# A change to a kernel

A Trainium2 kernel in raw Bass. Each change is traced through the code before it is run; then its result is given, and at the end why.

## The inputs

From the reference program:

~~~python
kernel_name = 'mk_flamingo_gated_d4_seqx_r8_1d4021'
~~~

The reference program's inputs, by name, type and shape:

~~~text
x: float32 [8, 256, 128]
ctx_1024: float32 [8, 256, 128]
mask_BxS2_if0: int32 [8, 256]
g_xattn: float32 [4]
g_ffn: float32 [4]
L0_ffn_ew: float32 [6, 3]
L0_ffn_act_w: float32 [6]
L0_ffn_We: float32 [20, 128, 128]
L0_ffn_be: float32 [20, 128]
L0_ffn_Wq: float32 [6, 128, 128]
L0_ffn_Wk: float32 [6, 128, 128]
L0_ffn_Wv: float32 [6, 128, 128]
L0_ffn_Wo: float32 [6, 128, 128]
L0_ffn_ln_g: float32 [128]
L0_ffn_ln_b: float32 [128]
L1_xattn_ln_gamma: float32 [128]
L1_xattn_ln_beta: float32 [128]
L1_xattn_w_q: float32 [128, 1024]
L1_xattn_w_kv: float32 [128, 2048]
L1_xattn_w_out: float32 [1024, 128]
L1_xattn_b_out: float32 [128]
L1_xattn_gate: float32 [1]
L1_ffn_clip_x: float32 [1]
L1_ffn_clip_down: float32 [1]
L1_ffn_w_gate: float32 [352, 128]
L1_ffn_w_up: float32 [352, 128]
L1_ffn_w_down: float32 [128, 352]
L2_xattn_W: float32 [128, 128]
L2_xattn_b: float32 [128]
L2_ffn_w1: float32 [512, 128]
L2_ffn_b1: float32 [512]
L2_ffn_w2: float32 [128, 512]
L2_ffn_b2: float32 [128]
L3_xattn_Wq: float32 [128, 128]
L3_xattn_bq: float32 [128]
L3_xattn_Wk: float32 [128, 128]
L3_xattn_bk: float32 [128]
L3_xattn_Wv: float32 [128, 128]
L3_xattn_bv: float32 [128]
L3_xattn_Wo: float32 [128, 128]
L3_xattn_bo: float32 [128]
L3_ffn_r1_w: float32 [64, 134]
L3_ffn_r1_b: float32 [64]
L3_ffn_r2_w: float32 [32, 64]
L3_ffn_w_up: float32 [32, 512, 128]
L3_ffn_w_down: float32 [32, 128, 256]
L3_ffn_a_up: float32 [16, 256, 128]
L3_ffn_a_down: float32 [16, 128, 128]
~~~

## The kernel

This version passes the check below. Parts that the changes do not touch are left out, as marked.

~~~python
from contextlib import ExitStack
import numpy as np
import concourse.bass as bass
from concourse import mybir
from concourse.alu_op_type import AluOpType as ALU
F32 = mybir.dt.float32
BF16 = mybir.dt.bfloat16
F32R = mybir.dt.float32r
U32 = mybir.dt.uint32
I32 = mybir.dt.int32
ACT = mybir.ActivationFunctionType
AX = mybir.AxisListType.X
RMAX = bass.bass_isa.ReduceOp.max
ds = bass.ds
P = 128
B, S, D = 8, 256, 128
NT = B * S // P
MASKED = -1.0e30
ROUND = 12582912.0
SLOT, PAD, TOP = 64, 3, 63
WARM = 10
class Flow:
    def __init__(self, name, dh, causal, units, node=False, padded=False):
        self.name, self.dh, self.causal, self.units = name, dh, causal, units
        self.node, self.padded = node, padded
        self.H = D // dh
        self.blocks = self.H // 2
        self.half = self.blocks // 2
        self.step = SLOT // dh
        self.pairs, self.outs = self.H // 2, self.H // 8
        self.copies = 6 + padded
        self.ring = 4 if node else 3
        self.turns = (5, 6, 7) if node else (5,)
        self.scale = float(dh) ** -0.5
# ... lines 35 to 106 left out
def flamingo(nc, T, out):
    with ExitStack() as ctx:
# ... lines 109 to 111 left out
        def sem(name):
            if name not in sems:
                sems[name] = ctx.enter_context(nc.semaphore(name))
            return sems[name]
        banks = ctx.enter_context(nc.psum_tensor("bank", [P, 8, 512], F32))
        bank = [banks[:, i, :] for i in range(8)]
        bank16 = [b.bitcast(BF16) for b in bank]
        ident = sb("ident", [P, P])
        identb = sb("identb", [P, P], BF16)
# ... lines 121 to 123 left out
        ones = sb("ones", [P, P])
        gates = sb("gates", [P, 8])
        X = sb("X", [P, NT, D])
        Qf = sb("Qf", [P, NT, D])
# ... lines 128 to 130 left out
        O = sb("O", [P, NT, D])
# ... lines 132 to 166 left out
        full = {"A": sem("full_act"), "D": sem("full_dve")}
        evac = {"A": sem("evac_act"), "D": sem("evac_dve")}
# ... lines 169 to 176 left out
        class Seat:
            def __init__(self, eng, chain=None):
                self.eng, self.chain = eng, chain
                self.links = 0
                self.barriers = 0
                self.uses = []
                self.emptied = {"A": 0, "D": 0}
                self.n = {}
            def count(self, name, k=1):
                self.n[name] = self.n.get(name, 0) + k
                return self.n[name]
            def link(self, ins):
                self.links += 1
                ins.then_inc(self.chain, 1)
                self.eng.wait_ge(self.chain, self.links)
            def barrier(self):
                self.barriers += 1
                self.eng.drain().then_inc(stage_done, 1)
                self.eng.wait_ge(stage_done, 5 * self.barriers)
            def settle(self):
                for who in "AD":
                    if self.emptied[who]:
                        self.eng.wait_ge(evac[who], self.emptied[who])
            def follow(self):
                for who in "AD":
                    past = [c for w, c in self.uses[:-3] if w == who]
                    if past:
                        self.eng.wait_ge(evac[who], past[-1])
# ... lines 205 to 209 left out
            def fill(self, who):
                j = self.next_bank(who)
                if j >= 8:
                    w, c = self.uses[j - 8]
                    self.eng.wait_ge(evac[w], c)
                return j % 8
            def take(self, who, me):
                j = self.next_bank(who)
                if who != me:
                    return None
                self.eng.wait_ge(full[me], self.emptied[me])
                return j % 8
        def rstd_dve(v, var, n, eps, scale):
# ... lines 223 to 225 left out
            d.drain().then_inc(ln_ask, 1)
            d.wait_ge(ln_answer, v.count("ln"))
# ... lines 228 to 233 left out
        def rstd_act(a, n):
            a.eng.wait_ge(ln_ask, a.count("ln"))
            a.eng.activation(st2[:, 0:n], st2[:, 0:n], ACT.Sqrt).then_inc(ln_answer, 1)
        def bc(ap, shape):
            return ap.to_broadcast(shape)
# ... lines 239 to 299 left out
        def flow_pool(g, L, base):
            e = g.eng
            for kind, u, j in L.events():
                if kind == "C":
                    if u >= 2:
                        e.wait_ge(L.stk_full, u - 1)
                    for k, src in enumerate((Qf, Kf)):
                        for t in range(2):
                            e.tensor_copy(L.permuted(L.order[:, u % 2, k, t, :], out=True),
                                          L.permuted(src[:, 2 * u + t, :])).then_inc(L.parts_in, 1)
# ... lines 310 to 320 left out
                elif kind == "S" and L.node:
# ... lines 322 to 326 left out
                    for k in range(2):
                        node = nodes[:, NODES[c][k][1], n * S:(n + 1) * S]
                        hi, lo = parts[:, u % 2, k, 0], parts[:, u % 2, k, 1]
                        e.tensor_copy(hi, node).then_inc(L.parts_in, 1)
                        e.wait_ge(L.parts_in, 4 * u + 2 * k + 1)
                        e.tensor_tensor(lo, node, hi.bitcast(F32), ALU.subtract).then_inc(L.parts_in, 1)
        def flow_pe(p, L, base):
# ... lines 334 to 357 left out
            def mask_a(g):
                if g > Pb + 1:
                    pe.wait_ge(max_done, g - 1)
                for t in range(2):
                    o = t * S + t * P
                    for x in range(2):
                        pe.matmul(bank[L.first(g - Pb) + x][:, o:o + P], identb[:, :], cmask[:, 0, :], start=(t == 0), stop=False,
                                  skip_group_check=True)
            for kind, u, j in L.events():
# ... lines 367 to 369 left out
                if kind == "W":
                    b = turning(kind, u, j)
                    pe.wait_ge(wd_in, 2 * u + 2)
                    for k in range(3):
                        e_ = NODES[u][k][0]
                        w = wd[:, k, :] if k < 2 else Wn[:, 2, u, :]
                        pe.matmul(b[:, k * P:(k + 1) * P], WeT[:, e_, :], w, start=True, stop=True,
                                  skip_group_check=True)
                        last = pe.matmul(b[:, 3 * P + k:3 * P + k + 1], w, beT[:, e_:e_ + 1], start=True, stop=True,
                                         skip_group_check=True)
# ... lines 380 to 388 left out
                elif kind == "S":
# ... lines 390 to 393 left out
                    for k in range(2):
                        hi, lo = parts[:, u % 2, k, 0], parts[:, u % 2, k, 1]
# ... lines 396 to 489 left out
        def flow_act(a, L, base):
# ... lines 491 to 493 left out
            for kind, u, j in L.events():
                g = Pb + L.pairs * u + j
                c, n = u // B, u % B
                if kind == "B":
# ... lines 498 to 501 left out
                    act.activation(Pp[:, g % 4, :, 0:w], banks[:, 2:4, 0:w], ACT.Exp,
                                   scale=L.scale).then_inc(exp_done, 1)
# ... lines 504 to 533 left out
                elif kind == "W":
                    b = bank[place[kind, u, j]]
                    act.wait_ge(w_full, u + 1)
                    for k in range(2):
                        last = act.activation(wst[:, u % 2, k, 0, :], b[:, k * P:(k + 1) * P], ACT.Identity,
                                              scale=ew[:, 3 * u + k:3 * u + k + 1])
                    last.then_inc(w_hi, 1)
        def flow_dve(v, L, base):
# ... lines 542 to 544 left out
            for kind, u, j in L.events():
                g = Pb + L.pairs * u + j
                c, n = u // B, u % B
                if kind == "A":
# ... lines 549 to 551 left out
                    A = banks[:, L.first(j):L.first(j) + 2, :]
                    if L.causal:
                        d.tensor_reduce(m[:, :, 0], A[:, :, 0:P], AX, ALU.max)
                        d.tensor_reduce(m[:, :, 1], A[:, :, S:2 * S], AX, ALU.max).then_inc(max_done, 1)
                    else:
                        d.tensor_reduce(m, A.rearrange("p h (t k) -> p h t k", t=2),
                                        AX, ALU.max).then_inc(max_done, 1)
# ... lines 559 to 576 left out
                elif kind == "R":
# ... lines 578 to 583 left out
                    d.reciprocal(R, o[:, :, :, L.dh:L.dh + 1]).then_inc(norm_done, 1)
                    d.wait_ge(norm_done, 2 * q + 1)
                    y = O[:, 2 * n:2 * n + 2, 8 * L.dh * j:8 * L.dh * (j + 1)]
                    d.tensor_tensor(y.rearrange("p t (x d) -> p t x d", d=L.dh), o[:, :, :, 0:L.dh],
                                    bc(R, [P, 2, 8, L.dh]), ALU.mult).then_inc(norm_done, 1)
# ... lines 589 to 603 left out
        def setup_sp(s):
            e = s.eng
            e.dma_start(X[:], x_rows).then_inc(dma_in, 16)
            e.dma_start(ident[:], T["c_ident"]).then_inc(dma_in, 16)
# ... lines 608 to 617 left out
        def setup_dve(v):
            v.eng.wait_ge(dma_in, 16 * v.count("in", N_IN))
# ... lines 620 to 622 left out
        def setup_act(a):
            a.eng.wait_ge(dma_in, 16 * a.count("in", N_IN))
            a.eng.activation(gates[:], gates[:], ACT.Tanh)
            a.barrier()
        def loaded(seat, n):
            seat.eng.wait_ge(dma_in, 16 * seat.count("in", n))
# ... lines 629 to 645 left out
        def l0x_sp(s):
# ... lines 647 to 653 left out
            def rows_out(b):
                e.wait_ge(norm_done, 2 * L0.outs * (b + 1))
                for j in range(2):
                    e.dma_start(T["s_heads"][b, :, j * P:(j + 1) * P, :].rearrange("h r d -> r h d"),
                                O[:, 2 * b + j, :].rearrange("p (h d) -> p h d", d=8)).then_inc(dma_out, 16)
            flow_sp(s, L0, bases[0], rows_out)
            e.wait_ge(dma_out, 16 * s.count("out", 2 * B))
# ... lines 661 to 675 left out
        def l0x_dve(v):
# ... lines 677 to 682 left out
            d.tensor_reduce(st1[:], xs, AX, ALU.add).then_inc(mean_ask, 1)
# ... lines 684 to 686 left out
            d.tensor_reduce(st1[:], sq, AX, ALU.add).then_inc(mean_ask, 1)
# ... lines 688 to 715 left out
        def transposes_pe(p, src, who="ADAD"):
# ... lines 717 to 722 left out
        def cols_pe(p, weight, srcT, who="ADAD"):
# ... lines 724 to 728 left out
        def rows_pe(p, srcT, weight, who="ADAD"):
# ... lines 730 to 737 left out
        def empty(seat, me, put, who="ADAD"):
            for c, w in enumerate(who):
                b = seat.take(w, me)
                if b is not None:
                    put(c, bank[b][:, :]).then_inc(evac[me], 1)
# ... lines 743 to 745 left out
                return seat.eng.copy(o, b) if me == "A" else seat.eng.tensor_copy(o, b)
# ... lines 747 to 758 left out
                return seat.eng.copy(o, i) if me == "A" else seat.eng.tensor_copy(o, i)
# ... lines 760 to 782 left out
        for c in range(6):
            nsrc = min(c + 1, 5)
            src = c - nsrc
# ... lines 786 to 789 left out
        def l0f_sp(s):
# ... lines 791 to 802 left out
            for dst, src in loads:
                e.dma_start(dst, src).then_inc(dma_in, 16)
# ... lines 805 to 923 left out
        def l1x_sp(s):
            e = s.eng
            for dst, src in ((w_q[:], T["L1_xattn_w_q"]), (w_kv[:], T["L1_xattn_w_kv"]),
# ... lines 927 to 931 left out
                e.dma_start(dst, src).then_inc(dma_in, 16)
# ... lines 933 to 954 left out
        def l1x_pe(p):
# ... lines 956 to 960 left out
            for kind, u, j in order1():
                g = 4 * u + j
                b, r = u // 2, u % 2
                if kind == "P":
# ... lines 965 to 969 left out
                    pe.matmul(bank[5][:, S:2 * S], w_kv[:, w], ctxA[:, b * S:(b + 1) * S],
                              start=True, stop=True, skip_group_check=True).then_inc(p_full, 1)
# ... lines 972 to 981 left out
                elif kind == "A":
# ... lines 983 to 985 left out
                    for t in range(2):
                        for x in range(2):
                            y = qk_hi[64 * x:64 * x + 64, r, j]
                            last = pe.matmul(bank[x][:, t * S:(t + 1) * S], y[:, t * P:(t + 1) * P], y[:, S:2 * S],
                                             start=(t == 0), stop=True, skip_group_check=True)
                    last.then_inc(l1_sm, 1)
                elif kind == "N":
# ... lines 993 to 996 left out
                    for t in range(2):
                        last = pe.transpose(bank16[6][:, t * P:(t + 1) * P], NM[:, t], identb[:, :])
                    last.then_inc(nm_full, 1)
                elif kind == "B":
# ... lines 1001 to 1005 left out
                    for t in range(2):
                        k = slice(S + t * P, S + (t + 1) * P)
                        for f in range(4):
                            for x in range(2):
                                rs = slice(64 * x, 64 * x + 64)
                                hi, lo = qk_hi[rs, r, j], qk_lo[rs, r, j]
                                w, m = ((hi[:, k], hi[:, 0:S]), (hi[:, k], lo[:, 0:S]), (lo[:, k], hi[:, 0:S]),
                                        (Esel[rs, 2 * j + x, :], NMT[rs, :]))[f]
                                last = pe.matmul(bank[2 + x][:, t * S:(t + 1) * S], w, m, start=(t == 0 and f == 0),
                                                 stop=(f == 3), skip_group_check=True)
                    last.then_inc(l1_st, 1)
                elif kind == "W":
# ... lines 1018 to 1023 left out
                    for k in range(2):
                        for x in range(2):
                            pe.matmul(y[64 * x:64 * x + 64, 0:S], Vr[:, u % 8, k, 2 * j + x, :],
                                      Pp[:, g % 4, x, k * S:(k + 1) * S], start=(k == 0), stop=(k == 1),
                                      skip_group_check=True)
                    pe.wait_ge(key_sum, g + 1)
                    for x in range(2):
                        last = pe.matmul(y[64 * x:64 * x + 64, S:2 * S], ones[:, 0:64], Psum[:, g % 2, x, :],
                                         start=True, stop=True, skip_group_check=True)
                    last.then_inc(l1_pv, 1)
                elif kind == "E":
# ... lines 1035 to 1037 left out
                    for c in range(8):
                        last = pe.matmul(bank[6][:, 0:S], w_out[:, c, :], AnT[:, u % 2, c, :], start=(c == 0),
                                         stop=(c == 7), skip_group_check=True)
                    last.then_inc(eo_full, 1)
                elif kind == "T":
                    pe.wait_ge(eo_copy, u + 1)
                    for t in range(2):
                        last = pe.transpose(bank[6][:, S + t * P:S + (t + 1) * P], outT[:, t * P:(t + 1) * P],
                                            ident[:, :])
                    last.then_inc(et_full, 1)
            p.barrier()
        def l1x_act(a):
# ... lines 1050 to 1055 left out
            empty(a, "A", put_affine(a, "A", xnT, gb[:, 0:1], gb[:, 1:2]))
            for kind, u, j in order1():
# ... lines 1058 to 1064 left out
                elif kind == "B":
# ... lines 1066 to 1068 left out
                    act.activation(Pp[:, g % 4], banks[:, 2:4, :], ACT.Exp,
                                   scale=float(DH1) ** -0.5).then_inc(l1_exp, 1)
# ... lines 1071 to 1074 left out
        def l1x_dve(v):
            d = v.eng
            ln_dve(v, X, Qf, 1e-5)
            ln_dve(v, Qf, Qf, 1e-5)
            loaded(v, 8)
            v.barrier()
            empty(v, "D", put_affine(v, "D", xnT, gb[:, 0:1], gb[:, 1:2]))
            v.link(d.tensor_tensor(g1[:], g1[:], gates[:, 1:2], ALU.mult))
            v.link(d.tensor_scalar(brow[:], brow[:], g1[:, 0:1], None, ALU.mult))
            v.link(d.tensor_tensor(X[:], X[:], bc(brow[:].unsqueeze(1), [P, NT, D]), ALU.add))
            for kind, u, j in order1():
                g = 4 * u + j
                b, r = u // 2, u % 2
                m = Mx[:, :, 8 * r:8 * r + 8]
                if kind == "P":
                    d.wait_ge(hi_done, g + 1)
                    d.tensor_tensor(qk_lo[:, r, j, :], bank[5], qk_hi[:, r, j, :].bitcast(F32),
                                    ALU.subtract).then_inc(lo_done, 1)
                elif kind == "A":
                    d.wait_ge(l1_sm, g + 1)
                    d.tensor_reduce(m[:, :, 2 * j:2 * j + 2].rearrange("p t h -> p h t"),
                                    banks[:, 0:2, :].rearrange("p h (t k) -> p h t k", t=2),
                                    AX, ALU.max).then_inc(l1_max, 1)
                    if j == 3:
                        d.wait_ge(l1_max, g + 1)
                        if u > 0:
                            d.wait_ge(nm_full, u)
                        top = bc(m.unsqueeze(2), [P, 2, 2, 8])
                        d.tensor_scalar(NMr[:, :, :, 0:8], top, -1.0, None, ALU.mult).then_inc(nm_in, 1)
                        d.wait_ge(nm_in, 3 * u + 1)
                        for x in range(2):
                            d.scalar_tensor_tensor(out=NMr[:, :, x, 8:16], in0=m, scalar=-1.0, in1=NMr[:, :, x, 0:8],
                                                   op0=ALU.mult, op1=ALU.subtract).then_inc(nm_in, 1)
                elif kind == "N":
                    d.wait_ge(nm_full, u + 1)
                    d.tensor_copy(NMT[:], bank16[6][:, 0:S]).then_inc(nm_free, 1)
                elif kind == "G":
                    d.wait_ge(l1_pv, g + 1)
                    if g > 0:
                        d.wait_ge(pair_done, 2 * g)
                    y = bank[4 + 3 * (j % 2)]
                    d.reciprocal(st1[:], y[:, S:2 * S]).then_inc(pair_done, 1)
                    d.wait_ge(pair_done, 2 * g + 1)
                    d.tensor_tensor(AnT[:, b % 2, 4 * r + j, :], y[:, 0:S], st1[:], ALU.mult).then_inc(pair_done, 1)
                elif kind == "T":
                    d.wait_ge(et_full, u + 1)
                    x = X[:, 2 * u:2 * u + 2, :]
                    d.scalar_tensor_tensor(out=x, in0=bank[6][:, S:2 * S].rearrange("p (t c) -> p t c", t=2),
# ... lines 1123 to 1134 stand in the diff
        xqT = sb("xqT", [P, B * S], BF16, scope=s3)
        hT = sb("hT", [P, 4, B * S], scope=s3)
        hq = sb("hq", [P, 4, B * S], BF16, scope=s3)
        gact = sb("gact", [P, 2, 512], scope=s3)
        w1 = sb("w1", [P, 2, 4, D], scope=s3)
        w1q = sb("w1q", [P, 2, 4, D], BF16, scope=s3)
        w1T = sb("w1T", [P, 2, 4, P], BF16, scope=s3)
        w2 = sb("w2", [P, 512], scope=s3)
        w2q = sb("w2q", [P, 512], BF16, scope=s3)
        w2T = sb("w2T", [P, 4, P], BF16, scope=s3)
        sw1 = sb("sw1", [P, 2, 4], scope=s3)
        iw1 = sb("iw1", [P, 2, 4], scope=s3)
        sw2 = sb("sw2", [P, 2], scope=s3)
        b1c = sb("b1c", [P, 4], scope=s3)
        b2c = sb("b2c", [P, 1], scope=s3)
        sx = sb("sx", [P, 4], scope=s3)
        clip = sb("clip", [P, 2], scope=s3)
        most = sb("most", [P, 16], scope=s3)
        top1 = sb("top1", [P, 2], scope=s3)
        diag = sb("diag", [P, 2, P], scope=s3)
# ... lines 1155 to 1170 stand in the diff
            else:
# ... lines 1172 to 1190 stand in the diff
            if Q.gated:
                v.link(d.tensor_scalar(sx[:, 2 * k:2 * k + 1], m, clip[:, k:k + 1], 1.0 / 127.0, ALU.mult, ALU.mult))
# ... lines 1193 to 1256 stand in the diff
            if not Q.gated:
                v.link(d.reciprocal(sw2[:, 1:2], sw2[:, 0:1]))
                v.link(d.tensor_tensor(b2c[:], b2c[:], sw2[:, 1:2], ALU.mult))
# ... lines 1260 to 1369 stand in the diff
        def x_loads(k):
            if k == 2:
                return [(Kf[:], T["ctx_1024"].rearrange("b (t p) c -> p (b t) c", p=P)),
                        (wx[:, 3], T["L2_WT"]), (bx[:, 3], row_bc("L2_xattn_b", D)),
                        (padi[:], T["mask_BxS2_if0"].unsqueeze(0).to_broadcast([16, B, S])),
                        (L2.rowk[:], T["c_rows"])]
            return ([(ctxT[:], T["ctxT"])] + [(wx[:, i], T[f"L3_W{n}T"]) for i, n in enumerate("qkvo")]
                    + [(bx[:, i], row_bc(f"L3_xattn_b{n}", D)) for i, n in enumerate("qkvo")]
                    + [(L3.rowk[:], T["c_rows"])])
        def x_sp(s, k):
            for dst, src in x_loads(k):
                s.eng.dma_start(dst, src).then_inc(dma_in, 16)
            s.count("in", len(x_loads(k)))
            s.barrier()
            flow_sp(s, attentions[k], bases[k])
            s.barrier()
            s.barrier()
        def x_pool(g, k):
            L = attentions[k]
            values_ones(g, L)
            if k == 3:
                g.eng.drain().then_inc(v_blank, 1)
            loaded(g, len(x_loads(k)))
            queries_blank(g, L)
            if k == 2:
                g.link(g.eng.tensor_copy(v_view(L)[:, :, :, 0:L.dh], Kf[:].rearrange("p t (h d) -> p t h d", d=L.dh)))
                g.link(g.eng.tensor_scalar(padr[:], padi[:], 1.0, MASKED, ALU.is_equal, ALU.mult))
            g.barrier()
            flow_pool(g, L, bases[k])
            g.barrier()
            g.barrier()
        def x_pe(p, k):
            loaded(p, len(x_loads(k)))
            if k == 3:
                p.eng.wait_ge(ln_ready, 1)
                transposes_pe(p, lambda t: Qf[:, t, :])
                rows_pe(p, ocol, wx[:, 0], who="DDDD")
                rows_pe(p, ctxT, wx[:, 1], who="DDDD")
                rows_pe(p, ctxT, wx[:, 2], who="DDDD")
# ... lines 1409 to 1411 left out
            transposes_pe(p, lambda t: O[:, t, :])
            rows_pe(p, ocol, wx[:, 3], who="DDDD")
            p.barrier()
        def x_act(a, k):
# ... lines 1416 to 1418 left out
            if k == 3:
                empty(a, "A", put_plain(a, "A", ocol))
                for _ in range(3):
                    empty(a, "A", None, who="DDDD")
# ... lines 1423 to 1425 left out
            empty(a, "A", put_plain(a, "A", ocol))
            empty(a, "A", None, who="DDDD")
            a.barrier()
        ln_ready, v_blank = sem("ln_ready"), sem("v_blank")
        def x_dve(v, k):
            d = v.eng
            L = attentions[k]
            ln_dve(v, X, Qf, 1e-5)
            loaded(v, len(x_loads(k)))
            if k == 3:
                d.drain().then_inc(ln_ready, 1)
                empty(v, "D", put_plain(v, "D", ocol))
                def biased(dst, i):
                    def put(c, b):
                        n = D // L.dh
                        if i == 2:
                            o = v_view(L)[:, 4 * c:4 * c + 4, :, 0:L.dh]
                            r = bx[:, i].rearrange("p (h d) -> p h d", d=L.dh).unsqueeze(1)
                            return d.tensor_tensor(o, b.rearrange("p (t h d) -> p t h d", t=4, d=L.dh),
                                                   bc(r, [P, 4, n, L.dh]), ALU.add)
                        return d.tensor_tensor(dst[:, 4 * c:4 * c + 4, :], b.rearrange("p (t c) -> p t c", t=4),
                                               bc(bx[:, i].unsqueeze(1), [P, 4, D]), ALU.add)
                    return put
                for i, dst in enumerate((Qf, Kf, V)):
                    if i == 2:
                        d.wait_ge(v_blank, 1)
                    empty(v, "D", biased(dst, i), who="DDDD")
            g = gates[:, k:k + 1]
            v.link(d.tensor_scalar(bx[:, 3], bx[:, 3], g, None, ALU.mult))
            v.link(d.tensor_tensor(X[:], X[:], bc(bx[:, 3].unsqueeze(1), [P, NT, D]), ALU.add))
# ... lines 1456 to 1458 left out
            empty(v, "D", put_plain(v, "D", ocol))
            def onto_x(c, b):
                x = X[:, 4 * c:4 * c + 4, :]
                return d.scalar_tensor_tensor(out=x, in0=b.rearrange("p (t c) -> p t c", t=4), scalar=g, in1=x,
                                              op0=ALU.mult, op1=ALU.add)
            empty(v, "D", onto_x, who="DDDD")
# ... lines 1465 to 1530 left out
        def moe_sp(s):
            e = s.eng
            for dst, src in moe_loads():
                e.dma_start(dst, src).then_inc(dma_in, 16)
# ... lines 1535 to 1576 left out
            for c in range(4):
                e.wait_ge(m_x, c + 1)
                e.dma_start(out.rearrange("b (t p) c -> p (b t) c", p=P)[:, 4 * c:4 * c + 4],
                            X[:, 4 * c:4 * c + 4]).then_inc(dma_out, 16)
# ... lines 1581 to 1604 left out
        def moe_pe(p):
# ... lines 1606 to 1642 left out
            def turn(e):
# ... lines 1644 to 1646 left out
                pe.transpose(bank[4][:, 0:CAP], xg[:, e % RING, 0:D], ident[0:CAP, 0:CAP]).then_inc(m_xt_full, 1)
# ... lines 1648 to 1680 left out
        def moe_act(a):
            act = a.eng
            rstd_act(a, NT)
            act.wait_ge(ln_ask, a.count("ln"))
# ... lines 1685 to 1688 left out
            for c, w in enumerate("ADAD"):
                b = a.take(w, "A")
                if b is not None:
                    act.copy(stT[0:7, c * 512:(c + 1) * 512], bank[b][0:7, :]).then_inc(evac["A"], 1)
            for c in range(4):
                b = a.take("A", "A")
                act.activation(hr[:, c * 512:(c + 1) * 512], bank[b][0:HID, :], ACT.Gelu).then_inc(evac["A"], 1)
            a.take("D", "A")
            act.wait_ge(ln_ask, a.count("ln"))
# ... lines 1698 to 1714 left out
            for e in range(E):
# ... lines 1716 to 1720 left out
                act.activation(sil[:, e % 2], bank[5 + e % 2][:, 0:3 * CAP].rearrange("p (k s) -> p k s", k=3),
                               ACT.Silu).then_inc(m_sil, 1)
# ... lines 1723 to 1725 left out
        def moe_dve(v):
# ... lines 1727 to 1735 left out
            d.drain().then_inc(ln_ask, 1)
# ... lines 1737 to 1742 left out
            d.wait_ge(ln_answer, v.count("ln"))
# ... lines 1744 to 1754 left out
            for c, w in enumerate("ADAD"):
                b = v.take(w, "D")
                if b is not None:
                    d.tensor_copy(stT[0:7, c * 512:(c + 1) * 512], bank[b][0:7, :]).then_inc(evac["D"], 1)
# ... lines 1759 to 1765 left out
            d.tensor_tensor(pr[:], lg, bc(m.unsqueeze(2), she), ALU.subtract).then_inc(evac["D"], 1)
            v.settle()
            d.drain().then_inc(ln_ask, 1)
            d.wait_ge(ln_answer, v.count("ln"))
# ... lines 1770 to 1793 left out
            d.tensor_copy(sc[:, 0], bank[b][:, :]).then_inc(evac["D"], 1)
            v.settle()
            def top(values, places, lists):
# ... lines 1797 to 1805 left out
            d.drain().then_inc(m_best, 1)
# ... lines 1807 to 1811 left out
            d.drain().then_inc(m_best, 1)
# ... lines 1813 to 1823 left out
            d.tensor_scalar(spare[:], slot[:, 0], 0.0, dump[:], ALU.is_le, ALU.mult).then_inc(evac["D"], 1)
# ... lines 1825 to 1880 left out
        def finish_sp(s):
            s.eng.wait_ge(dma_out, 16 * s.count("out", 0))
        block = ctx.enter_context(nc.Block())
        @block.sync
        def _(sp):
# ... lines 1886 to 1898 left out
        def _(pool):
# ... lines 1900 to 1911 left out
        def _(dve):
# ... lines 1913 to 1924 left out
        def _(pe):
# ... lines 1926 to 1938 left out
        def _(act):
# ... lines 1940 to 1986 left out
    arrays, T = {}, {}
    for name, a in laid.items():
        arrays[f"in_{name}"] = a
        T[name] = nc.dram_tensor(f"in_{name}", a.shape, _mybir.dt.from_np(a.dtype), kind="ExternalInput").ap()
# ... lines 1991 to 1993 left out
        T[y] = nc.dram_tensor(y, (2 * B * S + 2 * 80, D), F32, kind="Internal").ap()
# ... lines 1995 to 1999 left out
~~~

## The check

Each version is built for the chip and then run in the instruction-level simulator with its race detector on. The run must end, and the outputs must be finite and agree with the reference within bounds. A version can fail by a data race, a semaphore race, a deadlock, NaN or inf, wrong values, a read of memory that it has not written, or a refusal by the build. The simulator fills memory that was never written with NaN and refuses most reads of bytes that still belong to an earlier tile.

## Change 1, to the kernel above

~~~diff
--- before.py
+++ after.py
@@ -1123,12 +1123,12 @@
                                            scalar=g1[:, 0:1], in1=x, op0=ALU.mult, op1=ALU.add).then_inc(eo_free, 1)
             v.barrier()
         class Quant:
-            def __init__(self, gated, fb, names, gate):
-                self.gated, self.fb, self.names, self.gate = gated, fb, names, gate
-                self.F = 4 * fb
+            def __init__(self, i, gated, tiles, names, gate):
+                self.i, self.gated, self.tiles, self.names, self.gate = i, gated, tiles, names, gate
+                self.nk, self.F = len(tiles), sum(tiles)
                 self.nw = 2 if gated else 1
-        QUANTS = [Quant(True, 88, ("L1_ffn_w_gate", "L1_ffn_w_up", "L1_ffn_w_down"), 5),
-                  Quant(False, P, ("L2_ffn_w1", None, "L2_ffn_w2"), 6)]
+        QUANTS = [Quant(0, True, (P, P, 96), ("L1_ffn_w_gate", "L1_ffn_w_up", "L1_ffn_w_down"), 5),
+                  Quant(1, False, (P, P, P, P), ("L2_ffn_w1", None, "L2_ffn_w2"), 6)]
         assert QUANTS[0].F == 352 and QUANTS[1].F == 512
         s3 = ExitStack()
         xq = sb("xq", [P, NT, D], BF16, scope=s3)
@@ -1155,16 +1155,21 @@
         orow = sb("orow", [P, 2, P], scope=s3)
         s3.close()
         all_ask, all_done = sem("all_ask"), sem("all_done")
+        w_scaled, w_quant, x_quant, h_quant = sem("w_scaled"), sem("w_quant"), sem("x_quant"), sem("h_quant")
         def ffn_sp(s, Q, lay):
             e = s.eng
             for dst, src in lay:
                 e.dma_start(dst, src).then_inc(dma_in, 16)
             s.count("in", len(lay))
-            for _ in range(4):
+            for _ in range(2):
                 s.barrier()
         def ffn_loads(Q):
-            fb = Q.fb
-            lay = [(w1[0:fb, i], T[Q.names[i]].rearrange("(k p) d -> p k d", p=fb)) for i in range(Q.nw)]
+            lay = []
+            for i in range(Q.nw):
+                whole = sum(f == P for f in Q.tiles)
+                lay.append((w1[:, i, 0:whole], T[Q.names[i]][0:whole * P].rearrange("(k p) d -> p k d", p=P)))
+                if Q.gated:
+                    lay.append((w1[0:Q.tiles[2], i, 2], T[Q.names[i]][whole * P:Q.F]))
             lay.append((w2[:, 0:Q.F], T[Q.names[2]]))
             if Q.gated:
                 lay += [(clip[:, 0:1], row_bc("L1_ffn_clip_x", 1)), (clip[:, 1:2], row_bc("L1_ffn_clip_down", 1))]
@@ -1172,19 +1177,37 @@
                 lay += [(b1c[:], T["L2_b1"]), (b2c[:], T["L2_ffn_b2"].rearrange("(p a) -> p a", a=1))]
             return lay
         def ffn_pool(g, Q):
+            e = g.eng
             g.count("in", len(ffn_loads(Q)))
-            g.link(g.eng.memset(top1[:, 1:2], 0.0))
+            if Q.gated:
+                last = Q.tiles[2]
+                g.link(e.memset(w1[last:P, :, 2, :], 1.0))
+                g.link(e.memset(hT[last:P, 2, :], 0.0))
+            g.link(e.memset(top1[:, 1:2], 0.0))
             g.barrier()
-            for k in range(2):
-                g.eng.wait_ge(all_ask, g.count("all"))
-                g.eng.partition_all_reduce(top1[:, k:k + 1], top1[:, k:k + 1], P, bass.bass_isa.ReduceOp.max
-                                           ).then_inc(all_done, 1)
-                g.barrier()
+            def everywhere_pool(k):
+                e.wait_ge(all_ask, g.count("all"))
+                e.partition_all_reduce(top1[:, k:k + 1], top1[:, k:k + 1], P, bass.bass_isa.ReduceOp.max
+                                       ).then_inc(all_done, 1)
+            everywhere_pool(0)
+            e.wait_ge(w_scaled, Q.i + 1)
+            W, Wq = w1[:, 0:Q.nw, 0:Q.nk, :], w1q[:, 0:Q.nw, 0:Q.nk, :]
+            for i in range(Q.nw):
+                for k in range(Q.nk):
+                    o = w1[:, i, k, :]
+                    g.link(e.tensor_scalar(o, o, iw1[:, i, k:k + 1], ROUND, ALU.mult, ALU.add))
+            for i in range(Q.nw):
+                g.link(e.tensor_scalar(W[:, i], W[:, i], ROUND, -128.0, ALU.subtract, ALU.max))
+                last = e.tensor_scalar(Wq[:, i], W[:, i], 127.0, None, ALU.min)
+                if i < Q.nw - 1:
+                    g.link(last)
+            last.then_inc(w_quant, 1)
+            o = w2[:, 0:Q.F]
+            g.link(e.tensor_scalar(o, o, sw2[:, 1:2], ROUND, ALU.mult, ALU.add))
+            g.link(e.tensor_scalar(o, o, ROUND, -128.0, ALU.subtract, ALU.max))
+            e.tensor_scalar(w2q[:, 0:Q.F], o, 127.0, None, ALU.min).then_inc(w_quant, 1)
+            everywhere_pool(1)
             g.barrier()
-        def round_clip(v, src, dst, tmp, lo, hi):
-            d = v.eng
-            v.link(d.tensor_scalar(tmp, src, ROUND, ROUND, ALU.add, ALU.subtract))
-            v.link(d.tensor_scalar(dst, tmp, lo, hi, ALU.max, ALU.min))
         def act_scale(v, Q, k):
             d = v.eng
             m = top1[:, k:k + 1]
@@ -1193,64 +1216,66 @@
             else:
                 v.link(d.tensor_scalar(sx[:, 2 * k:2 * k + 1], m, 1e-8, 1.0 / 255.0, ALU.max, ALU.mult))
             v.link(d.reciprocal(sx[:, 2 * k + 1:2 * k + 2], sx[:, 2 * k:2 * k + 1]))
-        def everywhere(v, k):
-            v.eng.drain().then_inc(all_ask, 1)
-            v.eng.wait_ge(all_done, v.count("all"))
         def ffn_dve(v, Q):
             d = v.eng
-            fb, F, nw = Q.fb, Q.F, Q.nw
+            F, nw, nk = Q.F, Q.nw, Q.nk
             lo, hi = (-128.0, 127.0) if Q.gated else (0.0, 255.0)
             top = {"apply_absolute_value": Q.gated}
             ln_dve(v, X, Qf, 1e-5)
             loaded(v, len(ffn_loads(Q)))
             v.barrier()
             v.link(d.tensor_reduce(top1[:, 0:1], flat(Qf), AX, ALU.max, **top))
-            everywhere(v, 0)
+            d.drain().then_inc(all_ask, 1)
+            least = 0.0 if Q.gated else 1e-8
+            Sw, Iw = sw1[:, 0:nw, 0:nk], iw1[:, 0:nw, 0:nk]
+            for i in range(nw):
+                last = d.tensor_reduce(sw1[:, i, 0:nk], w1[:, i, 0:nk], AX, ALU.max, apply_absolute_value=True)
+            v.link(last)
+            v.link(d.tensor_reduce(sw2[:, 0:1], w2[:, 0:F], AX, ALU.max, apply_absolute_value=True))
+            d.tensor_scalar(Sw, Sw, least, 1.0 / 127.0, ALU.max, ALU.mult)
+            v.link(d.tensor_scalar(sw2[:, 0:1], sw2[:, 0:1], least, 1.0 / 127.0, ALU.max, ALU.mult))
+            d.reciprocal(Iw, Sw)
+            v.link(d.reciprocal(sw2[:, 1:2], sw2[:, 0:1]))
+            d.drain().then_inc(w_scaled, 1)
             if Q.gated:
                 v.link(d.tensor_scalar(clip[:], clip[:], 1.0, None, ALU.add))
                 v.link(d.reciprocal(clip[:], clip[:]))
+            d.wait_ge(all_done, v.count("all"))
             act_scale(v, Q, 0)
-            v.link(d.tensor_scalar(O[:], Qf[:], sx[:, 1:2], None, ALU.mult))
-            round_clip(v, O[:], xq[:], O[:], lo, hi)
-            W = w1[0:fb, 0:nw].rearrange("p a k d -> p (a k) d")
-            Sw, Iw = (t[0:fb, 0:nw].rearrange("p a k -> p (a k)") for t in (sw1, iw1))
-            v.link(d.tensor_reduce(Sw, W, AX, ALU.max, apply_absolute_value=True))
-            v.link(d.tensor_scalar(Sw, Sw, 0.0 if Q.gated else 1e-8, 1.0 / 127.0, ALU.max, ALU.mult))
-            v.link(d.reciprocal(Iw, Sw))
-            v.link(d.tensor_tensor(W, W, bc(Iw.unsqueeze(2), [fb, 4 * nw, D]), ALU.mult))
-            round_clip(v, W, w1q[0:fb, 0:nw].rearrange("p a k d -> p (a k) d"), W, -128.0, 127.0)
-            v.link(d.tensor_reduce(sw2[:, 0:1], w2[:, 0:F], AX, ALU.max, apply_absolute_value=True))
-            v.link(d.tensor_scalar(sw2[:, 0:1], sw2[:, 0:1], 0.0 if Q.gated else 1e-8, 1.0 / 127.0, ALU.max, ALU.mult))
-            v.link(d.reciprocal(sw2[:, 1:2], sw2[:, 0:1]))
-            v.link(d.tensor_scalar(w2[:, 0:F], w2[:, 0:F], sw2[:, 1:2], None, ALU.mult))
-            round_clip(v, w2[:, 0:F], w2q[:, 0:F], w2[:, 0:F], -128.0, 127.0)
-            v.link(d.tensor_scalar(Sw, Sw, sx[0:fb, 0:1], None, ALU.mult))
+            for c in range(4):
+                x, o = Qf[:, 4 * c:4 * c + 4], O[:, 4 * c:4 * c + 4]
+                v.link(d.tensor_scalar(o, x, sx[:, 1:2], ROUND, ALU.mult, ALU.add))
+                v.link(d.tensor_scalar(o, o, ROUND, lo, ALU.subtract, ALU.max))
+                d.tensor_scalar(xq[:, 4 * c:4 * c + 4], o, hi, None, ALU.min).then_inc(x_quant, 1)
+            v.link(d.tensor_scalar(Sw, Sw, sx[:, 0:1], None, ALU.mult))
             if not Q.gated:
-                v.link(d.reciprocal(iw1[:, 0], sw1[:, 0]))
-                v.link(d.tensor_tensor(b1c[:], b1c[:], iw1[:, 0], ALU.mult))
+                v.link(d.reciprocal(iw1[:, 1], sw1[:, 0]))
+                v.link(d.tensor_tensor(b1c[:], b1c[:], iw1[:, 1], ALU.mult))
                 v.link(d.tensor_scalar(b1c[:], b1c[:], ROUND, ROUND, ALU.add, ALU.subtract))
                 v.link(d.tensor_tensor(b1c[:], b1c[:], sw1[:, 0], ALU.mult))
-            v.link(d.memset(most[:], 0.0))
-            v.barrier()
+            d.drain().then_inc(x_quant, 1)
             empty(v, "D", ffn_put_t(v, "D", Q), who=FFN_T)
             for c in range(4):
-                for k in range(4):
-                    i = 4 * c + k
-                    o = hT[0:fb, k, c * 512:(c + 1) * 512]
+                for k in range(nk):
+                    i, f = nk * c + k, Q.tiles[k]
+                    o = hT[0:f, k, c * 512:(c + 1) * 512]
                     v.take("A", "D")
                     if Q.gated:
                         b = v.take("D", "D")
                         d.wait_ge(evac["A"], v.emptied["A"])
-                        d.scalar_tensor_tensor(out=o, in0=bank[b][0:fb, :], scalar=sw1[0:fb, 1, k:k + 1],
-                                               in1=gact[0:fb, i % 2, :], op0=ALU.mult,
+                        d.scalar_tensor_tensor(out=o, in0=bank[b][0:f, :], scalar=sw1[0:f, 1, k:k + 1],
+                                               in1=gact[0:f, i % 2, :], op0=ALU.mult,
                                                op1=ALU.mult).then_inc(evac["D"], 1)
-                        d.wait_ge(evac["D"], v.emptied["D"])
-                    else:
-                        d.wait_ge(evac["A"], v.emptied["A"])
-                    last = d.tensor_reduce(most[0:fb, i:i + 1], o, AX, ALU.max, **top)
+                if Q.gated:
+                    d.wait_ge(evac["D"], v.emptied["D"])
+                else:
+                    d.wait_ge(evac["A"], v.emptied["A"])
+                last = d.tensor_reduce(most[:, c:c + 1], hT[:, 0:nk, c * 512:(c + 1) * 512], mybir.AxisListType.XY,
+                                       ALU.max, **top)
             v.link(last)
-            v.link(d.tensor_reduce(top1[:, 1:2], most[:], AX, ALU.max))
-            everywhere(v, 1)
+            v.link(d.tensor_reduce(top1[:, 1:2], most[:, 0:4], AX, ALU.max))
+            d.drain().then_inc(all_ask, 1)
+            d.wait_ge(all_done, v.count("all"))
             act_scale(v, Q, 1)
             g = gates[:, Q.gate:Q.gate + 1]
             v.link(d.tensor_scalar(sw2[:, 0:1], sw2[:, 0:1], sx[:, 2:3], None, ALU.mult))
@@ -1260,110 +1285,117 @@
                 v.link(d.tensor_scalar(b2c[:], b2c[:], ROUND, ROUND, ALU.add, ALU.subtract))
                 v.link(d.tensor_tensor(b2c[:], b2c[:], sw2[:, 0:1], ALU.mult))
                 v.link(d.tensor_scalar(diag[:, 1], ident[:], b2c[:, 0:1], g, ALU.mult, ALU.mult))
-            v.link(d.tensor_scalar(diag[:, 0], ident[:], sw2[:, 0:1], g, ALU.mult, ALU.mult))
-            for k in range(4):
-                h = hT[0:fb, k]
-                v.link(d.tensor_scalar(h, h, sx[0:fb, 3:4], None, ALU.mult))
-                round_clip(v, h, hq[0:fb, k], h, lo, hi)
-            v.barrier()
+            d.tensor_scalar(diag[:, 0], ident[:], sw2[:, 0:1], g, ALU.mult, ALU.mult).then_inc(x_quant, 1)
+            def quantise(c):
+                h, o = hT[:, 0:nk, c * 512:(c + 1) * 512], hq[:, 0:nk, c * 512:(c + 1) * 512]
+                v.link(d.tensor_scalar(h, h, sx[:, 3:4], ROUND, ALU.mult, ALU.add))
+                v.link(d.tensor_scalar(h, h, ROUND, lo, ALU.subtract, ALU.max))
+                d.tensor_scalar(o, h, hi, None, ALU.min).then_inc(h_quant, 1)
             def rows_of(c, b):
                 return d.tensor_copy(orow[:].rearrange("p a c -> p (a c)"), b[:, 0:2 * P])
+            def add_rows(c):
+                b = bank[v.take("D", "D")]
+                t = O[:, 4 * c:4 * c + 4, :]
+                x = X[:, 4 * c:4 * c + 4, :]
+                row = bc(orow[:, 0].unsqueeze(1), [P, 4, D])
+                v.link(d.tensor_tensor(t, b.rearrange("p (t c) -> p t c", c=D), row, ALU.mult))
+                d.tensor_tensor(x, x, t, ALU.add).then_inc(evac["D"], 1)
+            quantise(0)
             empty(v, "D", rows_of, who="D")
             v.settle()
+            quantise(1)
+            add_rows(0)
+            quantise(2)
+            add_rows(1)
+            quantise(3)
             if not Q.gated:
+                v.settle()
                 v.link(d.tensor_tensor(X[:], X[:], bc(orow[:, 1].unsqueeze(1), [P, NT, D]), ALU.add))
+            add_rows(2)
+            add_rows(3)
             v.settle()
-            def add_rows(c, b):
-                t = O[:, 4 * c:4 * c + 4, :]
-                v.link(d.tensor_tensor(t, b.rearrange("p (t c) -> p t c", c=D),
-                                       bc(orow[:, 0].unsqueeze(1), [P, 4, D]), ALU.mult))
-                return d.tensor_tensor(X[:, 4 * c:4 * c + 4, :], X[:, 4 * c:4 * c + 4, :], t, ALU.add)
-            empty(v, "D", add_rows, who="DDDD")
             v.barrier()
         FFN_T = "ADAD"
         def ffn_put_t(seat, me, Q):
-            fb = Q.fb
             cp = seat.eng.copy if me == "A" else seat.eng.tensor_copy
             def put(c, b):
                 b = b.bitcast(BF16)
                 if c < 2:
                     return cp(xqT[:, c * 1024:(c + 1) * 1024], b)
                 if c == 2:
-                    n = 4 * Q.nw * fb
-                    return cp(w1T[:, 0:Q.nw, :, 0:fb].rearrange("p a k f -> p (a k) f"),
-                              b[:, 0:n].rearrange("p (x f) -> p x f", f=fb))
-                return cp(w2T[0:fb].rearrange("p k c -> p (k c)"), b[0:fb, 0:4 * P])
+                    n = Q.nk * Q.nw
+                    return cp(w1T[:].rearrange("p a k f -> p (a k) f")[:, 0:n],
+                              b[:, 0:n * P].rearrange("p (x f) -> p x f", f=P))
+                return cp(w2T[:, 0:Q.nk].rearrange("p k c -> p (k c)"), b[:, 0:Q.nk * P])
             return put
         def ffn_pe(p, Q):
             pe = p.eng
-            fb, nw = Q.fb, Q.nw
+            nw, nk = Q.nw, Q.nk
             p.count("in", len(ffn_loads(Q)))
             p.barrier()
-            p.barrier()
-            p.settle()
             for c, w in enumerate(FFN_T):
                 b = bank16[p.fill(w)]
                 if c < 2:
                     for k in range(8):
+                        if k % 4 == 0:
+                            pe.wait_ge(x_quant, 6 * Q.i + 2 * c + k // 4 + 1)
                         last = pe.transpose(b[:, k * P:(k + 1) * P], xq[:, 8 * c + k, :], identb[:, :])
                 elif c == 2:
-                    for x in range(4 * nw):
-                        last = pe.transpose(b[:, x * fb:(x + 1) * fb], w1q[0:fb, x // 4, x % 4, :],
-                                            identb[0:fb, 0:fb])
+                    pe.wait_ge(w_quant, 2 * Q.i + 1)
+                    for x in range(nk * nw):
+                        last = pe.transpose(b[:, x * P:(x + 1) * P], w1q[:, x // nk, x % nk, :], identb[:, :])
                 else:
-                    for k in range(4):
-                        last = pe.transpose(b[0:fb, k * P:(k + 1) * P], w2q[:, k * fb:(k + 1) * fb], identb[:, :])
+                    pe.wait_ge(w_quant, 2 * Q.i + 2)
+                    for k in range(nk):
+                        f = Q.tiles[k]
+                        last = pe.transpose(b[0:f, k * P:(k + 1) * P], w2q[:, k * P:k * P + f], identb[:, :])
                 last.then_inc(full[w], 1)
             p.settle()
             for c in range(4):
-                for k in range(4):
+                for k in range(nk):
                     for i, w in enumerate("AD" if Q.gated else "A"):
                         b = bank[p.fill(w)]
-                        pe.matmul(b[0:fb, :], w1T[:, i, k, 0:fb], xqT[:, c * 512:(c + 1) * 512],
+                        wk = w1T[:].rearrange("p a k f -> p (a k) f")[:, i * nk + k, 0:Q.tiles[k]]
+                        pe.matmul(b[0:Q.tiles[k], :], wk, xqT[:, c * 512:(c + 1) * 512],
                                   start=True, stop=True).then_inc(full[w], 1)
-            p.barrier()
-            p.settle()
+            pe.wait_ge(x_quant, 6 * Q.i + 6)
             b = bank[p.fill("D")]
-            for i in range(1 if Q.gated else 2):
-                last = pe.matmul(b[:, i * P:(i + 1) * P], ones[:, :], diag[:, i], start=True, stop=True,
-                                 skip_group_check=True)
-            if Q.gated:
-                last = pe.matmul(b[:, P:2 * P], ones[:, :], diag[:, 0], start=True, stop=True,
+            for i in range(2):
+                last = pe.matmul(b[:, i * P:(i + 1) * P], ones[:, :], diag[:, 0 if Q.gated else i], start=True, stop=True,
                                  skip_group_check=True)
             last.then_inc(full["D"], 1)
             for c in range(4):
+                pe.wait_ge(h_quant, 4 * Q.i + c + 1)
                 b = bank[p.fill("D")]
                 for t in range(4):
-                    for k in range(4):
-                        last = pe.matmul(b[:, t * P:(t + 1) * P], hq[0:fb, k, (4 * c + t) * P:(4 * c + t + 1) * P],
-                                         w2T[0:fb, k, :], start=(k == 0), stop=(k == 3), skip_group_check=True)
+                    for k in range(nk):
+                        f = Q.tiles[k]
+                        last = pe.matmul(b[:, t * P:(t + 1) * P], hq[0:f, k, (4 * c + t) * P:(4 * c + t + 1) * P],
+                                         w2T[0:f, k, :], start=(k == 0), stop=(k == nk - 1), skip_group_check=True)
                 last.then_inc(full["D"], 1)
             p.barrier()
         def ffn_act(a, Q):
             act = a.eng
-            fb = Q.fb
             rstd_act(a, NT)
             loaded(a, len(ffn_loads(Q)))
             if Q.gated:
                 a.link(act.activation(clip[:], clip[:], ACT.Exp, scale=-1.0))
             a.barrier()
-            a.barrier()
             empty(a, "A", ffn_put_t(a, "A", Q), who=FFN_T)
-            a.settle()
+            act.wait_ge(x_quant, 6 * Q.i + 5)
             for c in range(4):
-                for k in range(4):
-                    i = 4 * c + k
+                for k in range(Q.nk):
+                    i, f = Q.nk * c + k, Q.tiles[k]
                     b = a.take("A", "A")
                     if Q.gated:
                         if i >= 2:
                             act.wait_ge(evac["D"], a.emptied["D"] - 1)
-                        act.activation(gact[0:fb, i % 2, :], bank[b][0:fb, :], ACT.Silu,
-                                       scale=sw1[0:fb, 0, k:k + 1]).then_inc(evac["A"], 1)
+                        act.activation(gact[0:f, i % 2, :], bank[b][0:f, :], ACT.Silu,
+                                       scale=sw1[0:f, 0, k:k + 1]).then_inc(evac["A"], 1)
                         a.take("D", "A")
                     else:
                         act.activation(hT[:, k, c * 512:(c + 1) * 512], bank[b][:, :], ACT.Relu,
                                        scale=sw1[:, 0, k:k + 1], bias=b1c[:, k:k + 1]).then_inc(evac["A"], 1)
-            a.barrier()
             for _ in range(5):
                 a.take("D", "A")
             a.barrier()
~~~

### Trace

1. Hunks in order.
- `Quant` takes tiles: (P, P, 96) for gated, four of P otherwise; `nk` is 3 or 4.
- New semaphores `w_scaled`, `w_quant`, `x_quant`, `h_quant`; `ffn_sp` passes 2 barriers.
- `ffn_loads` splits `w1` by 128 rows.
- `ffn_pool` pads `w1` and `hT`, quantises `w1`, `w2`, and runs both all-reduces.
- `ffn_dve` computes weight scales early, quantises x in four chunks, reduces `hT` per 512 columns over XY, and interleaves `quantise` with `add_rows`.
- `ffn_put_t` copies full partitions into `w1T`, `w2T`.
- `ffn_pe` and `ffn_act` replace barriers with waits.

2. Barriers. SP has 2. Pool has one after the memsets and one at the end. DVE has one after `loaded` and one at the end. PE has one at the top and one at the end. ACT has one after `loaded` and one at the end. `stage_done` moves by 5 each time, so the five seats agree.

3. Loads. Gated `whole` = 2: rows 0:256 fill `w1[:, i, 0:2]`, rows 256:352 fill `w1[0:96, i, 2]`. The other 32 partitions come from `e.memset(w1[last:P, :, 2, :], 1.0)`, disjoint from the DMA. Ungated `whole` = 4, rows 0:512. Every seat counts `len(ffn_loads(Q))`, so the `dma_in` target is consistent. The memsets sit before Pool's barrier and start at partition 96; the stage before ends in a barrier, and DVE touches `w1`, `hT` only after the next one.

4. Weight scales. Do the `tensor_reduce` results reach `tensor_scalar(Sw, ...)` in time? `v.link(last)` waits on the second reduce, and VectorE is strict FIFO, so the first is complete too. `Sw` scaling is followed by a linked `sw2` scaling, then reciprocals, the second linked, then `d.drain().then_inc(w_scaled, 1)`. Pool waits for `Q.i + 1`: 1, then 2. All 128 rows of `w1` hold data; pad rows have maximum 1.0, so no reciprocal of zero arises there.

5. Pool against DVE. Pool reads `iw1[:, i, k]` and `sw2[:, 1:2]`. Meanwhile DVE rescales `Sw`, which Pool does not read. Ungated, DVE writes `iw1[:, 1]`, while Pool with nw = 1 reads `iw1[:, 0]`: disjoint. DVE's later `reciprocal(sw2[:, 1:2], ...)` follows `d.wait_ge(all_done, ...)` of round 2, which Pool raises after the linked `w2` product. That write is ordered.

6. Pool's chain. For nw = 2: i = 0 links both stages; i = 1 links the first and gives the last to `w_quant`. Then three `w2` operations, two linked, the last incrementing `w_quant`. PE waits 1 and 2 for Q0, 3 and 4 for Q1. Each operation keeps data in its own partitions, hence in its own Q7 core, and each dependent one waits anyway. All operands are SBUF, as GpSimd requires.

7. Rounding. x times scale plus 12582912 is stored as fp32, then subtract and max, then min into bf16. Earlier it was multiply, then add and subtract, then clip. Integers to 255 are exact in bf16, so values match.

8. `x_quant`. Four chunk increments, one drain, one on `diag[:, 0]`: six per Q. PE's waits are 1, 2 for c = 0 and 3, 4 for c = 1; these cover rows 0-3, 4-7, 8-11, 12-15. ACT waits `6 * Q.i + 5`, after `sw1` and `b1c`. PE waits `6 * Q.i + 6` before `diag`; `diag[:, 1]` is linked before it. One engine raises this semaphore, so no other increment can satisfy a wait.

9. Deadlock around the transposes? DVE needs `all_done` 1, which Pool raises before waiting on `w_scaled`. DVE then raises `x_quant` 1 to 5 without PE. PE fills c = 0, 1 from these and c = 2, 3 from Pool. ACT and DVE empty alternately. No cycle exists.

10. Transposed weights. Gated c = 2 holds 6 * 128 = 768 bf16 columns of 1024. `w1T` flattened takes slots 0..5 and the matmul picks `i * nk + k`: slot 5 for i = 1, k = 2. Ungated uses slots 0..3. The slice `0:Q.tiles[k]` drops pad columns 96-127.

11. Gated c = 3: the k = 2 transpose writes `b[0:96, 256:384]` from `w2q[:, 256:352]`, but the copy reads `b[:, 0:Q.nk * P]`. Partitions 96-127, bf16 columns 256-383, are old bank contents. Are they unwritten? The banks are one tensor, and the first attention stages and `l1x_pe` put full 128-partition fp32 results in them, for example `bank[x][:, t * S:(t + 1) * S]`. Barriers order those writes. Read as bf16, low halves of old fp32 words could form NaN patterns. They land in `w2T[96:128, 2]`, and the only reader takes `w2T[0:f, k, :]` with f = 96. No result depends on them; whether the check objects to such a copied pattern is not shown. This stays a risk.

12. PE bank reuse. `p.settle()` before the first fill is gone. `fill` waits for the use eight back, and the prior stage's barrier covers banks used outside it. The settle after c = 3 orders `xqT`, `w1T`, `w2T` before the matmuls.

13. The middle loop. Gated i = 0..11. ACT for i = 2 has emptied D = 2 + 2 = 4 and waits 3, i.e. DVE's use of trip 0, the last reader of `gact[:, 0]`. DVE waits `evac["A"]` before reading `gact`. At each c end DVE waits its own `evac["D"]`, or ACT's in the ungated case, then reduces [P, nk, 512] over XY into `most[:, c:c + 1]`. Rows 96-127 of `hT[:, 2]` are 0 from Pool's memset. All four columns of `most` are written, so dropping its memset is harmless.

14. The tail. `quantise(0)` raises `h_quant` 1; PE's wait for c is `4 * Q.i + c + 1`. DVE order is q0, rows, q1, add0, q2, add1, q3, add2, add3: each `add_rows(c)` follows `quantise(c)`. PE's D fills number 1 + 4, matching ACT's five takes and DVE's one plus four. `orow` is settled before `add_rows(0)`. The ungated bias add follows `v.settle()` and is linked before `add_rows(2)`. Gated `diag[:, 0]` serves both row matmuls, so both halves of `orow` are finite.

15. Weighing. Semaphore targets, barriers and index maps agree on every trip. The riskiest new access is the full-partition copy of `w2T` in step 11; `w2T[0:f, k, :]` keeps it out of the result. Should the version fail, a NaN pattern seen on that copy is the likeliest form. The forecast is a pass.

Verdict before the run: it passes the check (chance of passing: 66 in 100).

### Result

The version produced NaN or inf.

~~~text
NonfiniteError: bank has 10 nan elements, 0.020345052083333336%
~~~

## Trying a fix

Step 11 found this fault: 10 NaN in `bank` at 0.020345 % means 49152 elements, exactly the 128 × 384 bf16 view `b[:, 0:Q.nk * P]`. A repair must write partitions 96-127 of its last block; a zero-padded, full-width transpose does so while keeping the single copy.

~~~diff
--- before.py
+++ after.py
@@ -1184,4 +1184,5 @@
                 g.link(e.memset(w1[last:P, :, 2, :], 1.0))
                 g.link(e.memset(hT[last:P, 2, :], 0.0))
+                g.link(e.memset(w2q[:, Q.F:Q.nk * P], 0.0))
             g.link(e.memset(top1[:, 1:2], 0.0))
             g.barrier()
@@ -1348,6 +1349,5 @@
                     pe.wait_ge(w_quant, 2 * Q.i + 2)
                     for k in range(nk):
-                        f = Q.tiles[k]
-                        last = pe.transpose(b[0:f, k * P:(k + 1) * P], w2q[:, k * P:k * P + f], identb[:, :])
+                        last = pe.transpose(b[:, k * P:(k + 1) * P], w2q[:, k * P:(k + 1) * P], identb[:, :])
                 last.then_inc(full[w], 1)
             p.settle()
~~~

Columns 352 to 383 of `w2q` become zero before the Pool barrier, apart from the columns quantised later, so the three transposes fill all 384 bank columns on 128 partitions. The matmul still reads only 96 rows of the last block. No semaphore target that another engine waits on changes, and no space is added. The memset enters `w2q` as early as its neighbours enter `w1` and `hT`. The main remaining risk is a later fault that the NaN stop hid. Chance of passing: 86 in 100.

The patched version passed the check.

The pass confirms that the slots no transpose wrote were the source: with them filled, the full-width copy goes through. The patch cures the fault for the check. It adds no wait between engines; the `g.link` around the new `memset` adds one wait of Pool on its own chain. It gives up the short last transpose and costs one more Pool `memset`. The two hunks were tested only together, and the patched version was not run on a chip. The try says that a repair must write partitions 96-127 of the last block. That is too strong: splitting the copy in `ffn_put_t`, so that it takes only 96 partitions of that block, would also leave the old contents unread (not run).

## Why change 1 failed

The rule comes from the message: a NaN read as an operand of a copy like this one fails the check, whether or not a result uses it. Before the change, `b[0:fb, 0:4 * P]` copied only the partitions that its own transposes had written, so no old bank contents were read. By the code a chip's result is not harmed, since the one matmul on these bytes stops at `w2T[0:f, k, :]`; this was not run.

On a chip. Only the checker objects to this; by the code and the pages no harm to the result on a chip follows (not run).

The trace in hindsight. Step 11 found the place and the mechanism, then let "No result depends on them" carry the forecast and left open whether the check objects. Step 15 named a NaN on that copy as the likeliest failure, yet put the pass first.

The check lists "NaN or inf" beside wrong values, so an unused operand could already fail. The missing step was a count. The part that the three transposes leave unwritten is 32 partitions × 128 columns, or 4096 bf16 slots. If ordinary fp32 results lie there, which is likely, half the slots are low halves of words. About one arbitrary 16-bit pattern in 256 has an all-ones exponent, which gives some eight NaN or inf patterns. A run with none would be improbable.

Step 13 is loose: "emptied D = 2 + 2 = 4 and waits 3" counts from the start of this stage, whereas `emptied` accumulates over the kernel. Its relation, a wait for trip 0, holds. The patched version's pass shows no second fault.

To carry over. When a copy out of PSUM is widened to all partitions while one producer still writes a short tile, list the slots that the copy reads and its own producers did not write. Where a bf16 view covers old fp32 words there, estimate how many read as NaN, even if no later instruction uses them.
